# Row sums of the last two row groups taken from the transposed blocks, with a new load schedule, PSUM pair use and tail order

A Trainium2 kernel in raw Bass, reviewed for correctness before it was run.

## The reference

~~~python
import numpy as np
import jax
import jax.numpy as jnp
def _softmax(x, axis=-1):
    return jax.nn.softmax(x, axis=axis)
def _gelu(x):
    return jax.nn.gelu(x, approximate=True)
def _silu(x):
    return jax.nn.silu(x)
def _sigmoid(x):
    return jax.nn.sigmoid(x)
def _layernorm(x, axis=-1, eps=1e-05):
    m = jnp.mean(x, axis=axis, keepdims=True)
    v = jnp.var(x, axis=axis, keepdims=True)
    return (x - m) / jnp.sqrt(v + eps)
def _scatter_add(tgt, idx, src, axis=0):
    return tgt.at[idx].add(src)
def _segment_sum(src, seg, n):
    return jax.ops.segment_sum(src, seg, n)
kernel_name = 'mk_adj_resnorm_d1_adj_r2_9b4b28'
def setup_inputs(seed: int=0):
    np.random.seed(seed)
    _w = jnp.asarray
    def _rec_inputs():
        import jax
        import jax.numpy as jnp
        _gk = jax.random.key(seed)
        x = -0.0005207 + 1.001 * jax.random.normal(jax.random.fold_in(_gk, 1), (4096, 128), jnp.float32)
        _a = jax.random.bernoulli(jax.random.fold_in(_gk, 2), 0.000976562, (4096, 4096))
        _a = jnp.logical_or(_a, jnp.eye(4096, dtype=bool))
        _af = _a.astype(jnp.float32)
        _af = _af * jax.random.uniform(jax.random.fold_in(_gk, 3), (4096, 4096), jnp.float32, 0.05, 1)
        adj = _af
        return (x, adj)
    x, adj = _rec_inputs()
    def _L0_gnn_setup():
        import jax, jax.numpy as jnp
        import numpy as np
        N, IN_DIM, HID = (4096, 128, 128)
        def _gcn_layer(x, adj, W, b):
            d_inv_sqrt = (jnp.sum(adj, axis=1) + 1e-09) ** (-0.5)
            msg = d_inv_sqrt[:, None] * adj * d_inv_sqrt[None, :] @ x
            return jax.nn.relu(msg @ W + b)
        key = jax.random.key(seed)
        ks = jax.random.split(key, 9)
        feature_x = jax.random.normal(ks[0], (N, IN_DIM), dtype=jnp.float32)
        spatial_x = jax.random.normal(ks[1], (N, IN_DIM), dtype=jnp.float32)
        adj = jax.random.uniform(ks[2], (N, N), dtype=jnp.float32)
        s_in = 1.0 / np.sqrt(IN_DIM)
        s_hid = 1.0 / np.sqrt(2 * HID)
        W_f = jax.random.uniform(ks[3], (IN_DIM, HID), dtype=jnp.float32, minval=-s_in, maxval=s_in)
        b_f = jax.random.uniform(ks[4], (HID,), dtype=jnp.float32, minval=-s_in, maxval=s_in)
        W_s = jax.random.uniform(ks[5], (IN_DIM, HID), dtype=jnp.float32, minval=-s_in, maxval=s_in)
        b_s = jax.random.uniform(ks[6], (HID,), dtype=jnp.float32, minval=-s_in, maxval=s_in)
        W_att = jax.random.uniform(ks[7], (2 * HID, 1), dtype=jnp.float32, minval=-s_hid, maxval=s_hid)
        b_att = jax.random.uniform(ks[8], (1,), dtype=jnp.float32, minval=-s_hid, maxval=s_hid)
        return {'feature_x': feature_x, 'spatial_x': spatial_x, 'adj': adj, 'W_f': W_f, 'b_f': b_f, 'W_s': W_s, 'b_s': b_s, 'W_att': W_att, 'b_att': b_att}
    _L0_gnn_all = _L0_gnn_setup()
    _L0_gnn_in = {k: v for k, v in _L0_gnn_all.items() if k in ('spatial_x', 'W_f', 'b_f', 'W_s', 'b_s', 'W_att', 'b_att')}
    del _L0_gnn_all
    return {'x': x, 'adj': adj, 'L0_gnn_spatial_x': _L0_gnn_in['spatial_x'], 'L0_gnn_W_f': _L0_gnn_in['W_f'], 'L0_gnn_b_f': _L0_gnn_in['b_f'], 'L0_gnn_W_s': _L0_gnn_in['W_s'], 'L0_gnn_b_s': _L0_gnn_in['b_s'], 'L0_gnn_W_att': _L0_gnn_in['W_att'], 'L0_gnn_b_att': _L0_gnn_in['b_att']}
def reference(x, adj, L0_gnn_spatial_x, L0_gnn_W_f, L0_gnn_b_f, L0_gnn_W_s, L0_gnn_b_s, L0_gnn_W_att, L0_gnn_b_att):
    import jax
    import jax.numpy as jnp
    def _L0_gnn_ref(feature_x, spatial_x, adj, W_f, b_f, W_s, b_s, W_att, b_att):
        import jax, jax.numpy as jnp
        import numpy as np
        N, IN_DIM, HID = (4096, 128, 128)
        def _gcn_layer(x, adj, W, b):
            d_inv_sqrt = (jnp.sum(adj, axis=1) + 1e-09) ** (-0.5)
            msg = d_inv_sqrt[:, None] * adj * d_inv_sqrt[None, :] @ x
            return jax.nn.relu(msg @ W + b)
        H_f = _gcn_layer(feature_x, adj, W_f, b_f)
        H_s = _gcn_layer(spatial_x, adj, W_s, b_s)
        H_cat = jnp.concatenate([H_f, H_s], axis=1)
        attn = jax.nn.sigmoid(H_cat @ W_att + b_att)
        return attn * H_f + (1.0 - attn) * H_s
    x = _layernorm(x + _L0_gnn_ref(x, L0_gnn_spatial_x, adj, L0_gnn_W_f, L0_gnn_b_f, L0_gnn_W_s, L0_gnn_b_s, L0_gnn_W_att, L0_gnn_b_att), axis=-1)
    return x
_drawn_inputs = setup_inputs
def setup_inputs(seed=0):
    import zlib
    import numpy as np
    out = dict(_drawn_inputs(seed))
    spreads = {}
    factors = {'L0_gnn_b_f': 3.271, 'L0_gnn_b_s': 2.998, 'L0_gnn_W_att': 5.685}
    for name, (base, spread) in spreads.items():
        noise = np.random.default_rng([zlib.crc32(name.encode()), seed]).standard_normal(out[name].shape)
        drawn = base * np.exp(spread * noise) if base else spread * noise
        out[name] = jnp.asarray(drawn.astype(out[name].dtype))
    for name, factor in factors.items():
        out[name] = (out[name] * factor).astype(out[name].dtype)
    return out
~~~

## The kernel before

This version passed the check below.

~~~python
from contextlib import ExitStack
import concourse.bass as bass
from concourse import mybir
ALU = mybir.AluOpType
ACT = mybir.ActivationFunctionType
AX = mybir.AxisListType
F32 = mybir.dt.float32
F32R = mybir.dt.float32r
P = 128
IB = 512
GT = 4
RAWS = 3
SPLITS = 3
NATS = 3
YRING = 8
ROWS = 12
def plan(T):
    G = T // GT
    runs, items = [], []
    def spread(gs, tiles):
        new = [len(runs) + i for i in range(len(gs))]
        runs.extend((g, tiles, i) for i, g in enumerate(gs))
        items.extend([(e, t) for e in new] for t in tiles)
    def column(gs, tiles):
        new = [len(runs) + i for i in range(len(gs))]
        runs.extend((g, tiles, i % 4) for i, g in enumerate(gs))
        blocks = [(e, t) for e in new for t in tiles]
        items.extend(blocks[i:i + 4] for i in range(0, len(blocks), 4))
    low_gs, high_gs = list(range(4)), list(range(4, G))
    for tiles in ([0, 1], [2, 3]):
        spread(low_gs, tiles)
        column(high_gs, tiles)
    for s in range(1, G - 2):
        tiles = list(range(s * GT, (s + 1) * GT))
        if s <= 2:
            spread(low_gs, tiles)
            column(high_gs, tiles)
        else:
            column(low_gs + high_gs, tiles)
    first = len(runs)
    s6, s7 = list(range((G - 2) * GT, (G - 1) * GT)), list(range((G - 1) * GT, T))
    runs.extend((g, s6 + s7, g % 3) for g in range(G))
    order = [(0, s6), (1, s6), (0, s7), (1, s7)] + [(g, s) for g in range(2, G) for s in (s6, s7)]
    items.extend([(first + g, t) for t in s] for g, s in order)
    return runs, items
def build(nc, At, adj, xs_in, W_f, W_s, b_f, b_s, W_att, b_att, out):
    N = adj.shape[0]
    F = W_f.shape[0]
    H = W_f.shape[1]
    H2 = 2 * H
    T = N // P
    G = T // GT
    assert F == P and H == P and T % GT == 0 and G == 8
    runs, items = plan(T)
    K = len(items)
    FINAL = K - 2 * G
    FIRST_LAST = len(runs) - G
    BLK = GT * IB
    assert K == T * G // GT
    def sweeps(k):
        order, i = [], 0
        while i < GT:
            n = i
            while n < GT and items[k][n][0] == items[k][i][0]:
                n += 1
            order += [(j, half) for half in range(2) for j in range(i, n)]
            i = n
        return order
    done_no, last_signal, end_item = {}, {}, {}
    for k in range(K):
        for j, half in sweeps(k):
            e, t = items[k][j]
            if t == runs[e][1][-1]:
                done_no[e, half] = len(done_no) + 1
                last_signal[k] = ("half", len(done_no))
                end_item[e] = k
        j, half = sweeps(k)[-1]
        e, t = items[k][j]
        if t != runs[e][1][-1]:
            last_signal[k] = ("early", 1 + sum(s == "early" for s, n in last_signal.values()))
    evac_order = sorted(range(len(runs)), key=lambda e: done_no[e, 0])
    evac_no = {e: i for i, e in enumerate(evac_order)}
    ends = [end_item[FIRST_LAST + g] for g in range(G)]
    def same_pair_before(e):
        return max((evac_no[d] for d in range(e) if runs[d][2] == runs[e][2]), default=None)
    def same_group_before(e):
        return max((evac_no[d] for d in range(e) if runs[d][0] == runs[e][0]), default=None)
    STEADY = 12
    halves = {k: [] for k in range(K)}
    for k, r in [(0, 0), (1, 1), (4, 2), (5, 3), (8, 4), (9, 5), (10, 6), (11, 7)]:
        halves[k] = [(r, 0), (r, 1)]
    n, k = 16, STEADY
    while n < 2 * T:
        for _ in range(2 if (k - STEADY) % 3 == 0 else 1):
            if n < 2 * T:
                halves[k].append((n // 2, n % 2))
                n += 1
        k += 1
    def y_position(r):
        whole = next(k for k in range(K) if (r, 1) in halves[k])
        s = r // GT
        if s < 2:
            return whole
        free = (s - 1) * G + 2 + (r % GT if s < G - 1 else 0)
        return max(whole, free)
    y_at = {k: [] for k in range(K)}
    for r in range(T):
        y_at[y_position(r)].append(r)
    H_F, H_S, H_ALL = slice(0, H), slice(H, H2), slice(0, H2)
    DIF = slice(H2, H2 + F)
    L_MIX, L_JOIN, L_NORM = 3, 4, 6
    TAIL = G - 1
    PAIRS = [range(u, u + 2) for u in range((G - 1) * GT, T, 2)]
    def group_at(k, lag):
        return next((g for g in range(G) if FINAL + (ends[g] - FINAL) + lag == k), None)
    At_v = At.rearrange("(k p c) -> k p c", p=P, c=BLK)
    adj_v = adj.rearrange("(r p) (h c) -> r h p c", p=P, h=2)
    adj_q = adj.rearrange("(r p) (q c) -> r q p c", p=P, q=4)
    xs_v = xs_in.rearrange("(m p t f) -> m p t f", p=P, t=GT, f=H2)
    out_v = out.rearrange("(r p) f -> r p f", p=P)
    bf_v = b_f.rearrange("(a h) -> a h", a=1).to_broadcast([P, H])
    bs_v = b_s.rearrange("(a h) -> a h", a=1).to_broadcast([P, H])
    watt_v = W_att.rearrange("h a -> a h").to_broadcast([P, H2])
    batt_v = b_att.rearrange("(a h) -> a h", a=1).to_broadcast([P, 1])
    with ExitStack() as ctx:
        def sb(name, shape, dt=F32):
            return ctx.enter_context(nc.sbuf_tensor(name, shape, dt))
        def ps(name, shape, dt=F32):
            return ctx.enter_context(nc.psum_tensor(name, shape, dt))
        def sem(name):
            return ctx.enter_context(nc.semaphore(name))
        raw = sb("raw", [P, RAWS, BLK])
        nat = sb("nat", [P, NATS, N // 2])
        Ah = sb("Ah", [P, SPLITS, BLK], F32R)
        Al = sb("Al", [P, SPLITS, BLK], F32R)
        acc = sb("acc", [P, G, 2, IB])
        Yh = sb("Yh", [P, YRING, H2], F32R)
        Yl = sb("Yl", [P, YRING, H2], F32R)
        xs = sb("xs", [P, T, H2])
        rs = sb("rs", [P, T, 2])
        rs0 = sb("rs0", [P, 6])
        dg = sb("dg", [P, T])
        D = sb("D", [P, T])
        mhalf = sb("mhalf", [P, GT])
        epsc = sb("epsc", [P, GT])
        Wfs = sb("Wfs", [P, H2])
        bias = sb("bias", [P, H2])
        watt = sb("watt", [P, H2])
        batt = sb("batt", [P, 1])
        fin = sb("fin", [P, ROWS, H2 + F])
        lg = sb("lg", [P, T])
        att = sb("att", [P, T])
        st6 = sb("st6", [P, 6])
        mv = sb("mv", [P, T, 2])
        vare = sb("vare", [P, T])
        rstd = sb("rstd", [P, T])
        shift = sb("shift", [P, T])
        less = sb("less", [P, T])
        zero = sb("zero", [P, GT])
        sums = ps("sums", [P, 4, 2, IB])
        raw_in = [sem(f"raw_in{i}") for i in range(RAWS)]
        raw0_in = [sem(f"raw0_in{i}") for i in range(GT)]
        raw1_in = [sem(f"raw1_in{i}") for i in range(GT)]
        nat_in = [sem(f"nat_in{i}") for i in range(NATS)]
        nat0_in = [sem(f"nat0_in{i}") for i in range(4)]
        x_first = sem("x_first")
        xs_sem = [sem(f"xs_in{i}") for i in range(G)]
        const_in = sem("const_in")
        pool_const = sem("pool_const")
        rs_act = sem("rs_act")
        rs_dve = sem("rs_dve")
        part_ok = sem("part_ok")
        dg_ok = sem("dg_ok")
        D_ok = sem("D_ok")
        Yh_ok = sem("Yh_ok")
        Yl_ok = sem("Yl_ok")
        high_ok = sem("high_ok")
        low_ok = sem("low_ok")
        early_done = sem("early_done")
        half_done = sem("half_done")
        evac_ok = sem("evac_ok")
        w_ok = sem("w_ok")
        z_ok = sem("z_ok")
        relu_ok = sem("relu_ok")
        dif_ok = sem("dif_ok")
        res_ok = sem("res_ok")
        hw_ok = sem("hw_ok")
        logit_ok = sem("logit_ok")
        dlogit_ok = sem("dlogit_ok")
        gate_ok = sem("gate_ok")
        y_ok = sem("y_ok")
        stats_ok = sem("stats_ok")
        aggr_ok = sem("aggr_ok")
        vare_ok = sem("vare_ok")
        rstd_ok = sem("rstd_ok")
        less_ok = sem("less_ok")
        shift_ok = sem("shift_ok")
        norm_ok = sem("norm_ok")
        stored = sem("stored")
        block = ctx.enter_context(nc.Block())
        def item_done(eng, k):
            which, n = last_signal[k]
            eng.wait_ge(half_done if which == "half" else early_done, n)
        def raw_here(eng, k, piece):
            if k == 0:
                eng.wait_ge(raw0_in[piece], 16)
            elif k == 1:
                eng.wait_ge(raw1_in[piece], 16)
            else:
                slot = k % RAWS
                before = 1 if slot < 2 else 0
                eng.wait_ge(raw_in[slot], 16 * (k // RAWS + 1 - before))
        def pieces(k):
            return [(i, i + 1) for i in range(GT)] if k < 2 else [(0, GT)]
        def nat_here(eng, n):
            slot = n % NATS
            before = 1 if slot < 2 else 0
            eng.wait_ge(nat_in[slot], 16 * (n // NATS + 1 - before))
        def rows_summed(eng, n):
            if n < 2:
                eng.wait_ge(rs_act, 1 + n)
                eng.wait_ge(rs_dve, 1 + n)
            else:
                eng.wait_ge(rs_act, n + 1)
        @block.sync
        def _(sp):
            def load_item(k):
                if k >= RAWS:
                    sp.wait_ge(low_ok, GT * (k - RAWS + 1))
                if k < 2:
                    for i in range(GT):
                        sp.dma_start(raw[:, k, i * IB:(i + 1) * IB],
                                     At_v[k, :, i * IB:(i + 1) * IB]).then_inc((raw0_in, raw1_in)[k][i], 16)
                else:
                    sp.dma_start(raw[:, k % RAWS, :], At_v[k]).then_inc(raw_in[k % RAWS], 16)
            def load_half(r, h):
                n = 2 * r + h
                if r == 0:
                    for q in (2 * h, 2 * h + 1):
                        sp.dma_start(nat[:, h, (q % 2) * (N // 4):(q % 2 + 1) * (N // 4)],
                                     adj_q[0, q]).then_inc(nat0_in[q], 16)
                    return
                if n >= NATS:
                    rows_summed(sp, n - NATS)
                sp.dma_start(nat[:, n % NATS, :], adj_v[r, h]).then_inc(nat_in[n % NATS], 16)
            def load_x(m):
                sp.dma_start(xs[:, m * GT:(m + 1) * GT, :], xs_v[m]).then_inc(xs_sem[m], 16)
            for k in range(K):
                for r, h in halves[k]:
                    load_half(r, h)
                if k == 0:
                    sp.dma_start(xs[:, 0:1, :], xs_v[0, :, 0:1, :]).then_inc(x_first, 16)
                if k == 1:
                    sp.dma_start(xs[:, 1:GT, :], xs_v[0, :, 1:GT, :]).then_inc(xs_sem[0], 16)
                load_item(k)
                if k == 6:
                    load_x(1)
                if k % G == G - 1 and k // G + 2 < G:
                    load_x(k // G + 2)
                if k == 3 * G:
                    sp.dma_start(Wfs[:, 0:H], W_f).then_inc(const_in, 16)
                    sp.dma_start(Wfs[:, H:H2], W_s).then_inc(const_in, 16)
                    sp.dma_start(bias[:, 0:H], bf_v).then_inc(const_in, 16)
                    sp.dma_start(bias[:, H:H2], bs_v).then_inc(const_in, 16)
                    sp.dma_start(watt[:, :], watt_v).then_inc(const_in, 16)
                    sp.dma_start(batt[:, :], batt_v).then_inc(const_in, 16)
            for r in range(T):
                sp.wait_ge(norm_ok, r + 1)
                sp.dma_start(out_v[r], xs[:, r, 0:F]).then_inc(stored, 16)
            sp.wait_ge(stored, 16 * T)
        @block.tensor
        def _(pe):
            def block_of(k, j, half):
                e, t = items[k][j]
                g, tiles, pair = runs[e]
                first, last = t == tiles[0], t == tiles[-1]
                to = sums[:, pair, half, :]
                hs = slice(half * H, (half + 1) * H)
                cols = slice(j * IB, (j + 1) * IB)
                high, low = Ah[:, k % SPLITS, cols], Al[:, k % SPLITS, cols]
                pe.matmul(to, Yh[:, t % YRING, hs], high, start=first, stop=False)
                pe.matmul(to, Yl[:, t % YRING, hs], high, start=False, stop=False)
                mm = pe.matmul(to, Yh[:, t % YRING, hs], low, start=False, stop=last)
                if last:
                    mm.then_inc(half_done, 1)
                return mm
            def weigh(g):
                pe.wait_ge(evac_ok, 2 * (evac_no[FIRST_LAST + g] + 1))
                if g >= 1:
                    pe.wait_ge(z_ok, GT * g)
                for q in range(GT):
                    for half in range(2):
                        mm = pe.matmul(sums[:, 3, q // 2, (q % 2) * H2 + half * H:(q % 2) * H2 + (half + 1) * H],
                                       acc[:, g, half, q * P:(q + 1) * P],
                                       Wfs[:, half * H:(half + 1) * H], start=True, stop=True)
                    mm.then_inc(w_ok, 1)
            started = set()
            for k in range(K):
                pe.wait_ge(Yl_ok, max(t for e, t in items[k]) + 1)
                if k == FINAL:
                    pe.wait_ge(const_in, 16 * 6)
                if k >= 2:
                    pe.wait_ge(low_ok, GT * (k + 1))
                for step, (j, half) in enumerate(sweeps(k)):
                    if step == GT and group_at(k, 1) is not None:
                        weigh(group_at(k, 1))
                    if k < 2 and half == 0:
                        pe.wait_ge(low_ok, GT * k + j + 1)
                    e = items[k][j][0]
                    if e not in started:
                        started.add(e)
                        if same_pair_before(e) is not None:
                            pe.wait_ge(evac_ok, 2 * (same_pair_before(e) + 1))
                    mm = block_of(k, j, half)
                if last_signal[k][0] == "early":
                    mm.then_inc(early_done, 1)
            weigh(TAIL)
        @block.vector
        def _(dve):
            def low(k):
                if k >= SPLITS:
                    item_done(dve, k - SPLITS)
                for a, b in pieces(k):
                    raw_here(dve, k, a)
                    dve.wait_ge(high_ok, GT * k + b)
                    dve.tensor_tensor(Al[:, k % SPLITS, a * IB:b * IB], raw[:, k % RAWS, a * IB:b * IB],
                                      Ah[:, k % SPLITS, a * IB:b * IB],
                                      ALU.subtract).then_inc(low_ok, b - a)
                    if k < 2 and a == 0:
                        y_low(k)
            def y_low(r):
                dve.wait_ge(Yh_ok, r + 1)
                dve.wait_ge(D_ok, r + 1)
                if r >= YRING:
                    item_done(dve, 8 * (r // GT - 1) - 1)
                dve.scalar_tensor_tensor(out=Yl[:, r % YRING, :], in0=xs[:, r, :], scalar=D[:, r:r + 1],
                                         in1=Yh[:, r % YRING, :].bitcast(F32), op0=ALU.mult,
                                         op1=ALU.subtract).then_inc(Yl_ok, 1)
            def evacuate(e):
                g, tiles, pair = runs[e]
                for half in range(2):
                    dve.wait_ge(half_done, done_no[e, half])
                    if same_group_before(e) is None:
                        dve.tensor_copy(acc[:, g, half, :], sums[:, pair, half, :]).then_inc(evac_ok, 1)
                    else:
                        dve.wait_ge(evac_ok, 2 * same_group_before(e) + half + 1)
                        dve.tensor_tensor(acc[:, g, half, :], sums[:, pair, half, :], acc[:, g, half, :],
                                          ALU.add).then_inc(evac_ok, 1)
            def affine(r):
                q = r % GT
                dve.wait_ge(w_ok, 2 * (r // 2 + 1))
                if r == 0:
                    dve.wait_ge(const_in, 16 * 6)
                if r >= ROWS:
                    dve.wait_ge(y_ok, r - ROWS + 1)
                dve.scalar_tensor_tensor(out=fin[:, r % ROWS, H_ALL],
                                         in0=sums[:, 3, q // 2, (q % 2) * H2:(q % 2 + 1) * H2],
                                         scalar=D[:, r:r + 1], in1=bias[:, :], op0=ALU.mult,
                                         op1=ALU.add).then_inc(z_ok, 1)
            def tail_logit(r):
                dve.wait_ge(relu_ok, r + 1)
                dve.wait_ge(dif_ok, r + 1)
                dve.wait_ge(res_ok, r + 1)
                dve.scalar_tensor_tensor(out=fin[:, r % ROWS, H_ALL], in0=fin[:, r % ROWS, H_ALL], scalar=0.0,
                                         in1=watt[:, :], op0=ALU.add, op1=ALU.mult,
                                         accum_out=lg[:, r:r + 1]).then_inc(dlogit_ok, 1)
            def join(r):
                dve.wait_ge(gate_ok, r + 1)
                dve.wait_ge(dif_ok, r + 1)
                dve.wait_ge(res_ok, r + 1)
                dve.scalar_tensor_tensor(out=xs[:, r, 0:F], in0=fin[:, r % ROWS, DIF], scalar=att[:, r:r + 1],
                                         in1=xs[:, r, 0:F], op0=ALU.mult, op1=ALU.add).then_inc(y_ok, 1)
                dve.wait_ge(y_ok, r + 1)
                if r >= 1:
                    dve.wait_ge(aggr_ok, r)
                dve.bn_stats(st6[:, :], xs[:, r, 0:F]).then_inc(stats_ok, 1)
                dve.wait_ge(stats_ok, r + 1)
                dve.bn_aggr(mv[:, r, :], st6[:, :]).then_inc(aggr_ok, 1)
            def of_group(g):
                return range(g * GT, (g + 1) * GT)
            for q in (1, 3):
                dve.wait_ge(nat0_in[q], 16)
                dve.tensor_reduce(rs0[:, q:q + 1], nat[:, q // 2, N // 4:N // 2], AX.X,
                                  ALU.add).then_inc(rs_dve, 1)
            for k in range(K + 1):
                ended = [e for e in evac_order if end_item[e] == k - 2]
                if len(ended) == GT:
                    evacuate(ended.pop(0))
                if k < K:
                    low(k)
                    for r in y_at[k]:
                        if r >= 2:
                            y_low(r)
                for e in ended:
                    evacuate(e)
                g = group_at(k, L_JOIN)
                if g is not None:
                    for r in of_group(g):
                        join(r)
                g = group_at(k, L_MIX)
                if g is not None:
                    for r in of_group(g):
                        affine(r)
            evacuate(evac_order[-1])
            join(T - 2 * GT)
            join(T - 2 * GT + 1)
            for r in of_group(TAIL):
                affine(r)
            join(T - 2 * GT + 2)
            join(T - 2 * GT + 3)
            for r in of_group(TAIL):
                tail_logit(r)
            for r in of_group(TAIL):
                join(r)
        @block.scalar
        def _(act):
            def high(k):
                if k >= SPLITS:
                    item_done(act, k - SPLITS)
                for a, b in pieces(k):
                    raw_here(act, k, a)
                    act.activation(Ah[:, k % SPLITS, a * IB:b * IB], raw[:, k % RAWS, a * IB:b * IB],
                                   ACT.Copy).then_inc(high_ok, b - a)
                    if k < 2 and a == 0:
                        y_high(k)
            def row_sum(r, h):
                n = 2 * r + h
                if r == 0:
                    act.wait_ge(nat0_in[2 * h], 16)
                    act.activation(nat[:, h, 0:N // 4], nat[:, h, 0:N // 4], ACT.Copy,
                                   accum_out=rs0[:, 2 * h:2 * h + 1]).then_inc(rs_act, 1)
                    return
                nat_here(act, n)
                act.activation(nat[:, n % NATS, :], nat[:, n % NATS, :], ACT.Copy,
                               accum_out=rs[:, r, h:h + 1]).then_inc(rs_act, 1)
            def y_high(r):
                act.wait_ge(D_ok, r + 1)
                if r == 0:
                    act.wait_ge(x_first, 16)
                else:
                    act.wait_ge(xs_sem[r // GT], 16)
                if r >= YRING:
                    item_done(act, 8 * (r // GT - 1) - 1)
                act.activation(Yh[:, r % YRING, :], xs[:, r, :], ACT.Copy,
                               scale=D[:, r:r + 1]).then_inc(Yh_ok, 1)
            def relu(r):
                act.wait_ge(z_ok, r + 1)
                act.activation(fin[:, r % ROWS, H_ALL], fin[:, r % ROWS, H_ALL], ACT.Relu).then_inc(relu_ok, 1)
            def logits(r):
                act.wait_ge(hw_ok, r + 1)
                act.activation(fin[:, r % ROWS, H_ALL], fin[:, r % ROWS, H_ALL], ACT.Copy,
                               accum_out=lg[:, r:r + 1]).then_inc(logit_ok, 1)
            def gate(rows):
                a, b = rows[0], rows[-1] + 1
                if a < T - GT:
                    act.wait_ge(logit_ok, b)
                else:
                    act.wait_ge(dlogit_ok, b - (T - GT))
                act.activation(att[:, a:b], lg[:, a:b], ACT.Sigmoid, bias=batt[:, :]).then_inc(gate_ok, b - a)
            def normalise(r):
                act.wait_ge(shift_ok, r + 1)
                act.activation(xs[:, r, 0:F], xs[:, r, 0:F], ACT.Identity,
                               bias=shift[:, r:r + 1], scale=rstd[:, r:r + 1]).then_inc(norm_ok, 1)
            def of_group(g):
                return range(g * GT, (g + 1) * GT)
            for k in range(K + 2):
                if k < K:
                    for r, h in halves[k]:
                        row_sum(r, h)
                    high(k)
                    for r in y_at[k]:
                        if r >= 2:
                            y_high(r)
                if k == FINAL:
                    act.wait_ge(const_in, 16 * 6)
                g = group_at(k, L_JOIN)
                if g is not None:
                    for r in of_group(g):
                        logits(r)
                    gate(of_group(g))
                g = group_at(k, L_NORM)
                if g is not None:
                    for r in of_group(g):
                        normalise(r)
                g = group_at(k, L_MIX)
                if g is not None:
                    for r in of_group(g):
                        relu(r)
            for r in of_group(TAIL):
                relu(r)
            for r in of_group(TAIL - 1):
                normalise(r)
            for rows in PAIRS:
                gate(rows)
            for r in of_group(TAIL):
                normalise(r)
        @block.gpsimd
        def _(pool):
            def degree(r):
                rows_summed(pool, 2 * r + 1)
                pool.tensor_scalar(dg[:, r:r + 1], rs[:, r, 0:1], rs[:, r, 1:2], 1e-9,
                                   ALU.add, ALU.add).then_inc(dg_ok, 1)
                pool.wait_ge(dg_ok, r + 1)
                pool.tensor_tensor(D[:, r:r + 1], dg[:, r:r + 1], mhalf[:, 0:1], ALU.pow).then_inc(D_ok, 1)
            def degree_of_first():
                rows_summed(pool, 0)
                pool.tensor_scalar(rs0[:, 4:5], rs0[:, 0:1], rs0[:, 1:2], 1e-9,
                                   ALU.add, ALU.add).then_inc(part_ok, 1)
                rows_summed(pool, 1)
                pool.wait_ge(part_ok, 1)
                pool.tensor_scalar(dg[:, 0:1], rs0[:, 2:3], rs0[:, 3:4], rs0[:, 4:5],
                                   ALU.add, ALU.add).then_inc(dg_ok, 1)
                pool.wait_ge(dg_ok, 1)
                pool.tensor_tensor(D[:, 0:1], dg[:, 0:1], mhalf[:, 0:1], ALU.pow).then_inc(D_ok, 1)
            def mix(r):
                f = fin[:, r % ROWS, :]
                pool.wait_ge(relu_ok, r + 1)
                pool.tensor_tensor(f[:, DIF], f[:, H_F], f[:, H_S], ALU.subtract).then_inc(dif_ok, 1)
                pool.tensor_tensor(xs[:, r, 0:F], xs[:, r, 0:F], f[:, H_S], ALU.add).then_inc(res_ok, 1)
                if r < T - GT:
                    pool.wait_ge(dif_ok, r + 1)
                    pool.wait_ge(res_ok, r + 1)
                    pool.tensor_tensor(f[:, H_ALL], f[:, H_ALL], watt[:, :], ALU.mult).then_inc(hw_ok, 1)
            def deviation(rows):
                a, b = rows[0], rows[-1] + 1
                pool.wait_ge(aggr_ok, b)
                pool.tensor_tensor(vare[:, a:b], mv[:, a:b, 1], epsc[:, 0:b - a], ALU.add).then_inc(vare_ok, b - a)
                pool.tensor_tensor(less[:, a:b], zero[:, 0:b - a], mv[:, a:b, 0], ALU.subtract).then_inc(less_ok, b - a)
                pool.wait_ge(vare_ok, b)
                pool.tensor_tensor(rstd[:, a:b], vare[:, a:b], mhalf[:, 0:b - a], ALU.pow).then_inc(rstd_ok, b - a)
                pool.wait_ge(rstd_ok, b)
                pool.wait_ge(less_ok, b)
                pool.tensor_tensor(shift[:, a:b], less[:, a:b], rstd[:, a:b], ALU.mult).then_inc(shift_ok, b - a)
            pool.memset(mhalf[:, :], -0.5).then_inc(pool_const, 1)
            pool.memset(epsc[:, :], 1e-5).then_inc(pool_const, 1)
            pool.memset(zero[:, :], 0.0).then_inc(pool_const, 1)
            pool.wait_ge(pool_const, 3)
            degree_of_first()
            for r in range(1, T):
                degree(r)
            pool.wait_ge(const_in, 16 * 6)
            for g in range(G):
                if g >= 1 and g < TAIL:
                    deviation(range((g - 1) * GT, g * GT))
                for r in range(g * GT, (g + 1) * GT):
                    mix(r)
            deviation(range((TAIL - 1) * GT, TAIL * GT))
            for rows in PAIRS:
                deviation(rows)
def kernel(**inputs):
    import numpy as np
    import concourse.bacc as bacc
    from concourse.bass_utils import run_bass_kernel_spmd
    nc = bacc.Bacc("TRN2", target_bir_lowering=False, num_devices=1)
    adj = np.ascontiguousarray(inputs["adj"])
    T = adj.shape[0] // P
    runs, items = plan(T)
    At = np.empty((len(items), P, GT, IB), adj.dtype)
    for k, blocks in enumerate(items):
        for j, (e, t) in enumerate(blocks):
            g = runs[e][0]
            At[k, :, j, :] = adj[g * IB:(g + 1) * IB, t * P:(t + 1) * P].T
    both = np.concatenate([inputs["x"], inputs["L0_gnn_spatial_x"]], axis=1)
    both = both.reshape(T // GT, GT, P, -1).transpose(0, 2, 1, 3)
    arrays = {"in_At": At.reshape(-1), "in_adj": adj, "in_xs": np.ascontiguousarray(both).reshape(-1)}
    for name in ["W_f", "W_s", "b_f", "b_s", "W_att", "b_att"]:
        arrays[f"in_{name}"] = np.ascontiguousarray(inputs[f"L0_gnn_{name}"])
    args = [nc.dram_tensor(name, a.shape, F32, kind="ExternalInput").ap() for name, a in arrays.items()]
    args.append(nc.dram_tensor("out", inputs["x"].shape, F32, kind="ExternalOutput").ap())
    build(nc, *args)
    return run_bass_kernel_spmd(nc, [arrays], core_ids=[0]).results[0]["out"]
~~~

## The change

The change cuts the second read of `adj`. For the last eight row tiles, only the last quarter of each row is still loaded in natural layout. The other three quarters are summed on GpSimd from the transposed blocks already in `raw`, then folded across partitions by a small matmul with `ones`. Natural-layout loads become a flat list of parts spread over the items. The stage before the last runs on three PSUM pairs so that pair 3 is free for the fold, and the tail of the vector, scalar and GpSimd work is reordered to shorten the finish.

~~~diff
--- before.py
+++ after.py
@@ -20,24 +20,24 @@
     def spread(gs, tiles):
         new = [len(runs) + i for i in range(len(gs))]
         runs.extend((g, tiles, i) for i, g in enumerate(gs))
         items.extend([(e, t) for e in new] for t in tiles)
-    def column(gs, tiles):
+    def column(gs, tiles, pairs=4):
         new = [len(runs) + i for i in range(len(gs))]
-        runs.extend((g, tiles, i % 4) for i, g in enumerate(gs))
+        runs.extend((g, tiles, i % pairs) for i, g in enumerate(gs))
         blocks = [(e, t) for e in new for t in tiles]
         items.extend(blocks[i:i + 4] for i in range(0, len(blocks), 4))
     low_gs, high_gs = list(range(4)), list(range(4, G))
     for tiles in ([0, 1], [2, 3]):
         spread(low_gs, tiles)
         column(high_gs, tiles)
     for s in range(1, G - 2):
         tiles = list(range(s * GT, (s + 1) * GT))
-        if s <= 2:
+        if s < G - 3:
             spread(low_gs, tiles)
             column(high_gs, tiles)
         else:
-            column(low_gs + high_gs, tiles)
+            column(high_gs[2:] + low_gs + high_gs[:2], tiles, 3)
     first = len(runs)
     s6, s7 = list(range((G - 2) * GT, (G - 1) * GT)), list(range((G - 1) * GT, T))
     runs.extend((g, s6 + s7, g % 3) for g in range(G))
     order = [(0, s6), (1, s6), (0, s7), (1, s7)] + [(g, s) for g in range(2, G) for s in (s6, s7)]
@@ -84,33 +84,41 @@
     def same_pair_before(e):
         return max((evac_no[d] for d in range(e) if runs[d][2] == runs[e][2]), default=None)
     def same_group_before(e):
         return max((evac_no[d] for d in range(e) if runs[d][0] == runs[e][0]), default=None)
-    STEADY = 12
-    halves = {k: [] for k in range(K)}
+    BY_COLUMN = [G - 2, G - 1]
+    FULL = (G - 2) * GT
+    parts = {k: [] for k in range(K)}
     for k, r in [(0, 0), (1, 1), (4, 2), (5, 3), (8, 4), (9, 5), (10, 6), (11, 7)]:
-        halves[k] = [(r, 0), (r, 1)]
-    n, k = 16, STEADY
-    while n < 2 * T:
-        for _ in range(2 if (k - STEADY) % 3 == 0 else 1):
-            if n < 2 * T:
-                halves[k].append((n // 2, n % 2))
-                n += 1
-        k += 1
+        parts[k] = [2 * r, 2 * r + 1]
+    for n in range(16, 2 * FULL):
+        parts[max(12, n - 5) if n < 2 * (FULL - GT) else n - 8].append(n)
+    for i in range(2 * GT):
+        parts[FINAL - 5 + i // 2].append(2 * FULL + i)
+    def tile_of(n):
+        return n // 2 if n < 2 * FULL else FULL + n - 2 * FULL
+    def last_part(r):
+        return 2 * r + 1 if r < FULL else 2 * FULL + r - FULL
+    def summed_blocks(k):
+        return [j for j, (e, t) in enumerate(items[k]) if k < FINAL and runs[e][0] in BY_COLUMN]
+    def blocks_summed(k):
+        return sum(len(summed_blocks(i)) for i in range(k + 1))
+    COLLECT = FINAL - 6
     def y_position(r):
-        whole = next(k for k in range(K) if (r, 1) in halves[k])
+        whole = next(k for k in range(K) if last_part(r) in parts[k])
         s = r // GT
         if s < 2:
             return whole
-        free = (s - 1) * G + 2 + (r % GT if s < G - 1 else 0)
+        free = (s - 1) * G + 2
         return max(whole, free)
     y_at = {k: [] for k in range(K)}
     for r in range(T):
         y_at[y_position(r)].append(r)
     H_F, H_S, H_ALL = slice(0, H), slice(H, H2), slice(0, H2)
     DIF = slice(H2, H2 + F)
-    L_MIX, L_JOIN, L_NORM = 3, 4, 6
+    L_MIX, L_LOGIT, L_JOIN, L_NORM = 3, 5, 6, 8
     TAIL = G - 1
+    BY_DVE = T - 2 * GT
     PAIRS = [range(u, u + 2) for u in range((G - 1) * GT, T, 2)]
     def group_at(k, lag):
         return next((g for g in range(G) if FINAL + (ends[g] - FINAL) + lag == k), None)
     At_v = At.rearrange("(k p c) -> k p c", p=P, c=BLK)
@@ -138,8 +146,10 @@
         Yl = sb("Yl", [P, YRING, H2], F32R)
         xs = sb("xs", [P, T, H2])
         rs = sb("rs", [P, T, 2])
         rs0 = sb("rs0", [P, 6])
+        S = sb("S", [P, len(BY_COLUMN), IB])
+        ones = sb("ones", [P, 1])
         dg = sb("dg", [P, T])
         D = sb("D", [P, T])
         mhalf = sb("mhalf", [P, GT])
         epsc = sb("epsc", [P, GT])
@@ -169,8 +179,11 @@
         pool_const = sem("pool_const")
         rs_act = sem("rs_act")
         rs_dve = sem("rs_dve")
         part_ok = sem("part_ok")
+        block_sum_ok = sem("block_sum_ok")
+        collected = sem("collected")
+        column_ok = sem("column_ok")
         dg_ok = sem("dg_ok")
         D_ok = sem("D_ok")
         Yh_ok = sem("Yh_ok")
         Yl_ok = sem("Yl_ok")
@@ -215,40 +228,43 @@
         def nat_here(eng, n):
             slot = n % NATS
             before = 1 if slot < 2 else 0
             eng.wait_ge(nat_in[slot], 16 * (n // NATS + 1 - before))
-        def rows_summed(eng, n):
+        def part_summed(eng, n):
+            eng.wait_ge(rs_act, n + 1)
             if n < 2:
-                eng.wait_ge(rs_act, 1 + n)
                 eng.wait_ge(rs_dve, 1 + n)
-            else:
-                eng.wait_ge(rs_act, n + 1)
         @block.sync
         def _(sp):
             def load_item(k):
                 if k >= RAWS:
                     sp.wait_ge(low_ok, GT * (k - RAWS + 1))
+                    if summed_blocks(k - RAWS):
+                        sp.wait_ge(block_sum_ok, blocks_summed(k - RAWS))
                 if k < 2:
                     for i in range(GT):
                         sp.dma_start(raw[:, k, i * IB:(i + 1) * IB],
                                      At_v[k, :, i * IB:(i + 1) * IB]).then_inc((raw0_in, raw1_in)[k][i], 16)
                 else:
                     sp.dma_start(raw[:, k % RAWS, :], At_v[k]).then_inc(raw_in[k % RAWS], 16)
-            def load_half(r, h):
-                n = 2 * r + h
+            def load_part(n):
+                r = tile_of(n)
                 if r == 0:
-                    for q in (2 * h, 2 * h + 1):
-                        sp.dma_start(nat[:, h, (q % 2) * (N // 4):(q % 2 + 1) * (N // 4)],
+                    for q in (2 * n, 2 * n + 1):
+                        sp.dma_start(nat[:, n, (q % 2) * (N // 4):(q % 2 + 1) * (N // 4)],
                                      adj_q[0, q]).then_inc(nat0_in[q], 16)
                     return
                 if n >= NATS:
-                    rows_summed(sp, n - NATS)
-                sp.dma_start(nat[:, n % NATS, :], adj_v[r, h]).then_inc(nat_in[n % NATS], 16)
+                    part_summed(sp, n - NATS)
+                if r < FULL:
+                    sp.dma_start(nat[:, n % NATS, :], adj_v[r, n % 2]).then_inc(nat_in[n % NATS], 16)
+                else:
+                    sp.dma_start(nat[:, n % NATS, 0:N // 4], adj_q[r, 3]).then_inc(nat_in[n % NATS], 16)
             def load_x(m):
                 sp.dma_start(xs[:, m * GT:(m + 1) * GT, :], xs_v[m]).then_inc(xs_sem[m], 16)
             for k in range(K):
-                for r, h in halves[k]:
-                    load_half(r, h)
+                for n in parts[k]:
+                    load_part(n)
                 if k == 0:
                     sp.dma_start(xs[:, 0:1, :], xs_v[0, :, 0:1, :]).then_inc(x_first, 16)
                 if k == 1:
                     sp.dma_start(xs[:, 1:GT, :], xs_v[0, :, 1:GT, :]).then_inc(xs_sem[0], 16)
@@ -293,8 +309,17 @@
                         mm = pe.matmul(sums[:, 3, q // 2, (q % 2) * H2 + half * H:(q % 2) * H2 + (half + 1) * H],
                                        acc[:, g, half, q * P:(q + 1) * P],
                                        Wfs[:, half * H:(half + 1) * H], start=True, stop=True)
                     mm.then_inc(w_ok, 1)
+            def collect():
+                pe.wait_ge(block_sum_ok, blocks_summed(FINAL))
+                pe.wait_ge(evac_ok, 2 * (max(evac_no[e] for e in range(FIRST_LAST) if runs[e][2] == 3) + 1))
+                for i in range(len(BY_COLUMN)):
+                    for q in range(GT):
+                        c = i * GT + q
+                        mm = pe.matmul(sums[:, 3, 0, c:c + 1], S[:, i, q * P:(q + 1) * P], ones[:, :],
+                                       start=True, stop=True)
+                mm.then_inc(collected, 1)
             started = set()
             for k in range(K):
                 pe.wait_ge(Yl_ok, max(t for e, t in items[k]) + 1)
                 if k == FINAL:
@@ -313,8 +338,10 @@
                             pe.wait_ge(evac_ok, 2 * (same_pair_before(e) + 1))
                     mm = block_of(k, j, half)
                 if last_signal[k][0] == "early":
                     mm.then_inc(early_done, 1)
+                if k == COLLECT:
+                    collect()
             weigh(TAIL)
         @block.vector
         def _(dve):
             def low(k):
@@ -356,9 +383,9 @@
                 dve.scalar_tensor_tensor(out=fin[:, r % ROWS, H_ALL],
                                          in0=sums[:, 3, q // 2, (q % 2) * H2:(q % 2 + 1) * H2],
                                          scalar=D[:, r:r + 1], in1=bias[:, :], op0=ALU.mult,
                                          op1=ALU.add).then_inc(z_ok, 1)
-            def tail_logit(r):
+            def own_logit(r):
                 dve.wait_ge(relu_ok, r + 1)
                 dve.wait_ge(dif_ok, r + 1)
                 dve.wait_ge(res_ok, r + 1)
                 dve.scalar_tensor_tensor(out=fin[:, r % ROWS, H_ALL], in0=fin[:, r % ROWS, H_ALL], scalar=0.0,
@@ -381,36 +408,40 @@
             for q in (1, 3):
                 dve.wait_ge(nat0_in[q], 16)
                 dve.tensor_reduce(rs0[:, q:q + 1], nat[:, q // 2, N // 4:N // 2], AX.X,
                                   ALU.add).then_inc(rs_dve, 1)
-            for k in range(K + 1):
+            for k in range(K):
                 ended = [e for e in evac_order if end_item[e] == k - 2]
-                if len(ended) == GT:
+                while ended and (k < G or len(ended) == GT):
                     evacuate(ended.pop(0))
-                if k < K:
-                    low(k)
-                    for r in y_at[k]:
-                        if r >= 2:
-                            y_low(r)
-                for e in ended:
-                    evacuate(e)
+                low(k)
+                for r in y_at[k]:
+                    if r >= 2:
+                        y_low(r)
                 g = group_at(k, L_JOIN)
                 if g is not None:
                     for r in of_group(g):
                         join(r)
+                for e in ended:
+                    evacuate(e)
                 g = group_at(k, L_MIX)
                 if g is not None:
                     for r in of_group(g):
                         affine(r)
+            for r in of_group(TAIL - 2):
+                join(r)
+            for r in of_group(TAIL - 1):
+                affine(r)
+            for r in of_group(TAIL - 1):
+                own_logit(r)
+            for r in of_group(TAIL - 1)[:-1]:
+                join(r)
             evacuate(evac_order[-1])
-            join(T - 2 * GT)
-            join(T - 2 * GT + 1)
+            join(BY_DVE + GT - 1)
             for r in of_group(TAIL):
                 affine(r)
-            join(T - 2 * GT + 2)
-            join(T - 2 * GT + 3)
             for r in of_group(TAIL):
-                tail_logit(r)
+                own_logit(r)
             for r in of_group(TAIL):
                 join(r)
         @block.scalar
         def _(act):
@@ -422,18 +453,22 @@
                     act.activation(Ah[:, k % SPLITS, a * IB:b * IB], raw[:, k % RAWS, a * IB:b * IB],
                                    ACT.Copy).then_inc(high_ok, b - a)
                     if k < 2 and a == 0:
                         y_high(k)
-            def row_sum(r, h):
-                n = 2 * r + h
+            def row_sum(n):
+                r = tile_of(n)
                 if r == 0:
-                    act.wait_ge(nat0_in[2 * h], 16)
-                    act.activation(nat[:, h, 0:N // 4], nat[:, h, 0:N // 4], ACT.Copy,
-                                   accum_out=rs0[:, 2 * h:2 * h + 1]).then_inc(rs_act, 1)
+                    act.wait_ge(nat0_in[2 * n], 16)
+                    act.activation(nat[:, n, 0:N // 4], nat[:, n, 0:N // 4], ACT.Copy,
+                                   accum_out=rs0[:, 2 * n:2 * n + 1]).then_inc(rs_act, 1)
                     return
                 nat_here(act, n)
-                act.activation(nat[:, n % NATS, :], nat[:, n % NATS, :], ACT.Copy,
+                width, h = (N // 2, n % 2) if r < FULL else (N // 4, 0)
+                act.activation(nat[:, n % NATS, 0:width], nat[:, n % NATS, 0:width], ACT.Copy,
                                accum_out=rs[:, r, h:h + 1]).then_inc(rs_act, 1)
+            def column_sums():
+                act.wait_ge(collected, 1)
+                act.activation(rs[:, FULL:T, 1], sums[:, 3, 0, 0:T - FULL], ACT.Copy).then_inc(column_ok, 1)
             def y_high(r):
                 act.wait_ge(D_ok, r + 1)
                 if r == 0:
                     act.wait_ge(x_first, 16)
@@ -451,30 +486,31 @@
                 act.activation(fin[:, r % ROWS, H_ALL], fin[:, r % ROWS, H_ALL], ACT.Copy,
                                accum_out=lg[:, r:r + 1]).then_inc(logit_ok, 1)
             def gate(rows):
                 a, b = rows[0], rows[-1] + 1
-                if a < T - GT:
+                if a < BY_DVE:
                     act.wait_ge(logit_ok, b)
                 else:
-                    act.wait_ge(dlogit_ok, b - (T - GT))
+                    act.wait_ge(dlogit_ok, b - BY_DVE)
                 act.activation(att[:, a:b], lg[:, a:b], ACT.Sigmoid, bias=batt[:, :]).then_inc(gate_ok, b - a)
             def normalise(r):
                 act.wait_ge(shift_ok, r + 1)
                 act.activation(xs[:, r, 0:F], xs[:, r, 0:F], ACT.Identity,
                                bias=shift[:, r:r + 1], scale=rstd[:, r:r + 1]).then_inc(norm_ok, 1)
             def of_group(g):
                 return range(g * GT, (g + 1) * GT)
-            for k in range(K + 2):
-                if k < K:
-                    for r, h in halves[k]:
-                        row_sum(r, h)
-                    high(k)
-                    for r in y_at[k]:
-                        if r >= 2:
-                            y_high(r)
+            for k in range(K):
+                for n in parts[k]:
+                    row_sum(n)
+                high(k)
+                if k == COLLECT + 3:
+                    column_sums()
+                for r in y_at[k]:
+                    if r >= 2:
+                        y_high(r)
                 if k == FINAL:
                     act.wait_ge(const_in, 16 * 6)
-                g = group_at(k, L_JOIN)
+                g = group_at(k, L_LOGIT)
                 if g is not None:
                     for r in of_group(g):
                         logits(r)
                     gate(of_group(g))
@@ -485,8 +521,18 @@
                 g = group_at(k, L_MIX)
                 if g is not None:
                     for r in of_group(g):
                         relu(r)
+            for r in of_group(TAIL - 2):
+                logits(r)
+            gate(of_group(TAIL - 2))
+            for r in of_group(TAIL - 1):
+                relu(r)
+            for r in of_group(TAIL - 3):
+                normalise(r)
+            gate(of_group(TAIL - 1))
+            for r in of_group(TAIL - 2):
+                normalise(r)
             for r in of_group(TAIL):
                 relu(r)
             for r in of_group(TAIL - 1):
                 normalise(r)
@@ -496,29 +542,39 @@
                 normalise(r)
         @block.gpsimd
         def _(pool):
             def degree(r):
-                rows_summed(pool, 2 * r + 1)
+                part_summed(pool, last_part(r))
+                if r >= FULL:
+                    pool.wait_ge(column_ok, 1)
                 pool.tensor_scalar(dg[:, r:r + 1], rs[:, r, 0:1], rs[:, r, 1:2], 1e-9,
                                    ALU.add, ALU.add).then_inc(dg_ok, 1)
                 pool.wait_ge(dg_ok, r + 1)
                 pool.tensor_tensor(D[:, r:r + 1], dg[:, r:r + 1], mhalf[:, 0:1], ALU.pow).then_inc(D_ok, 1)
             def degree_of_first():
-                rows_summed(pool, 0)
+                part_summed(pool, 0)
                 pool.tensor_scalar(rs0[:, 4:5], rs0[:, 0:1], rs0[:, 1:2], 1e-9,
                                    ALU.add, ALU.add).then_inc(part_ok, 1)
-                rows_summed(pool, 1)
+                part_summed(pool, 1)
                 pool.wait_ge(part_ok, 1)
                 pool.tensor_scalar(dg[:, 0:1], rs0[:, 2:3], rs0[:, 3:4], rs0[:, 4:5],
                                    ALU.add, ALU.add).then_inc(dg_ok, 1)
                 pool.wait_ge(dg_ok, 1)
                 pool.tensor_tensor(D[:, 0:1], dg[:, 0:1], mhalf[:, 0:1], ALU.pow).then_inc(D_ok, 1)
+            def sum_block(k, j):
+                g = runs[items[k][j][0]][0] - BY_COLUMN[0]
+                n = blocks_summed(k - 1) + summed_blocks(k).index(j)
+                raw_here(pool, k, j)
+                if n >= 1:
+                    pool.wait_ge(block_sum_ok, n)
+                pool.tensor_tensor(S[:, g, :], S[:, g, :], raw[:, k % RAWS, j * IB:(j + 1) * IB],
+                                   ALU.add).then_inc(block_sum_ok, 1)
             def mix(r):
                 f = fin[:, r % ROWS, :]
                 pool.wait_ge(relu_ok, r + 1)
                 pool.tensor_tensor(f[:, DIF], f[:, H_F], f[:, H_S], ALU.subtract).then_inc(dif_ok, 1)
                 pool.tensor_tensor(xs[:, r, 0:F], xs[:, r, 0:F], f[:, H_S], ALU.add).then_inc(res_ok, 1)
-                if r < T - GT:
+                if r < BY_DVE:
                     pool.wait_ge(dif_ok, r + 1)
                     pool.wait_ge(res_ok, r + 1)
                     pool.tensor_tensor(f[:, H_ALL], f[:, H_ALL], watt[:, :], ALU.mult).then_inc(hw_ok, 1)
             def deviation(rows):
@@ -533,19 +589,28 @@
                 pool.tensor_tensor(shift[:, a:b], less[:, a:b], rstd[:, a:b], ALU.mult).then_inc(shift_ok, b - a)
             pool.memset(mhalf[:, :], -0.5).then_inc(pool_const, 1)
             pool.memset(epsc[:, :], 1e-5).then_inc(pool_const, 1)
             pool.memset(zero[:, :], 0.0).then_inc(pool_const, 1)
-            pool.wait_ge(pool_const, 3)
+            pool.memset(S[:, :, :], 0.0).then_inc(pool_const, 1)
+            pool.memset(ones[:, :], 1.0).then_inc(pool_const, 1)
+            pool.wait_ge(pool_const, 5)
             degree_of_first()
-            for r in range(1, T):
-                degree(r)
+            for k in range(FINAL + 1):
+                for r in range(1, T):
+                    if last_part(r) in parts[k]:
+                        degree(r)
+                for j in summed_blocks(k):
+                    sum_block(k, j)
             pool.wait_ge(const_in, 16 * 6)
             for g in range(G):
-                if g >= 1 and g < TAIL:
+                if g == TAIL:
                     deviation(range((g - 1) * GT, g * GT))
                 for r in range(g * GT, (g + 1) * GT):
                     mix(r)
-            deviation(range((TAIL - 1) * GT, TAIL * GT))
+                if 1 <= g < TAIL - 1:
+                    deviation(range((g - 1) * GT, g * GT))
+                if g == TAIL - 2:
+                    deviation(range(g * GT, (g + 1) * GT))
             for rows in PAIRS:
                 deviation(rows)
 def kernel(**inputs):
     import numpy as np
~~~

## The check

The check is the build for the chip, then a run in the instruction-level simulator with its race detector on. The run must end, and the outputs must be finite and agree with the reference within bounds. The ways it can end:

A. it passes
B. a data race: two accesses to the same memory (SBUF, PSUM or DRAM) that nothing orders, a PSUM bank conflict among them
C. a semaphore race: a wait that different increments can meet, or an increment or clear that is not ordered with a wait and can change what the wait sees
D. deadlock or hang: instructions wait on each other for ever, whether the build finds the cycle, the simulator stops, or the run times out
E. NaN or inf turns up in an output or on the way
F. wrong values: finite, but they differ from the reference by more than the check allows
G. a read of memory that was never written or still holds another tile's data, or an access out of bounds
H. the build refuses the kernel: no space, an operand or instruction that the hardware rules do not allow, or a check of the builder such as low-precision accumulation
I. the chip stops the program with an error

## The review, before the run

Sizes: T=32, G=8, K=64, FINAL=48, FULL=24, COLLECT=42.

**Part schedule and `nat` slots (least trust).** The line is `parts[max(12, n - 5) if n < 2 * (FULL - GT) else n - 8].append(n)`. It puts n=37, 38, 39 at k=32, 33, 34. It also puts n=40, 41, 42 at k=32, 33, 34. The order on SP and ACT is therefore 37, 40, 38, 41, 39, 42, 43. `part_summed` still waits `rs_act >= n + 1`, which assumes ascending order.

- Load 40 (slot 1) waits for 38 increments. Part 37 gives the 38th, so this is safe.
- Load 41 (slot 2) waits for 39. Part 40 gives the 39th, while part 38, the current owner of slot 2, gives the 40th.
- SP thus issues the DMA of 41 into `nat[:, 2, :]` while 38 may be in flight and ACT has not summed it. Nothing orders the two DMA writes, nor 41's write against ACT's in-place `activation` on that slot. The Trainium skill's DMA page says two DMAs on one queue are not ordered.
- Load 42 over 39 in slot 0 has the same fault.
- `nat_in[2]` then has two DMAs in flight, and ACT's wait for 16*13 can be met by a mix of their increments.

**Degree order.** GpSimd walks k and picks `last_part(r) in parts[k]`. Part 41 is at k=33 and part 39 at k=34, so the order is r=18, 20, 19. In `degree(20)`, `dg_ok` reaches 20 and `pool.wait_ge(dg_ok, r + 1)` wants 21. The missing increment belongs to `degree(19)`, later on the same engine. GpSimd stops, and ACT then stops in `y_high(19)`.

**Second wait cycle.** `y_position(24)` is max(43, 42)=43, so ACT runs `y_high(24)` at k=43 and waits `D_ok >= 25`. `degree(24)` waits `column_ok`, which ACT signals only in `column_sums()` at k=45. That hangs even with the parts in order.

The slot 2 overlap comes before both hangs: `degree(20)` needs `rs_act >= 42`, which comes after part 41 was loaded and summed.

**Checked and found safe**
- `S`: 48 blocks (24 tiles, two groups). Each add waits `block_sum_ok >= n`, and the memset is covered by `pool_const >= 5`.
- `raw` reuse: `load_item` waits both `low_ok` and `block_sum_ok` for k-3.
- PSUM pair 3: run 47 is its last user, and `collect` waits `evac_ok >= 96`. `weigh(0)` follows ACT's read through `column_ok`, `D_ok` and `Yl_ok`.
- `collect` maths: rows 3072 onward, columns 0..3071 from `S`, the last quarter from `adj_q[r, 3]`. Column c matches tile 24+c.
- Repeated `start=True` in one bank clears bits but keeps data, and each output has its own column. `weigh` already relies on this.
- Pairs in the last stages: every reuse waits on `same_pair_before`, and the evacuation order stays ascending.
- Evacuating before `low(k)` for k<8 needs only PE items up to k-2, whose inputs are issued earlier.
- `Yh`/`Yl` ring: tile 28 reuses tile 20's slot after item 47.
- Tail: in-loop lags plus the trailing calls cover every group once in affine, logits, join and normalise.
- SBUF: about 207.5 KB per partition against the roughly 208 KiB the skill's SBUF page gives as usable.
- Numerics: fp32 adds and an fp32 matmul by ones, well within normal bounds.

The version cannot pass. The open question is which fault is reported first. With the detector on during the run, the overlapping accesses to `nat` slot 2 occur before GpSimd blocks. The memory write of part 41 also precedes its semaphore increment.

A 0.01, B 0.52, C 0.17, D 0.27, E 0.00, F 0.01, G 0.01, H 0.01, I 0.00

Forecast: B

## The result

The version failed with a data race.

~~~text
RaceCondition: Single-core race (core 0)
WRITE(nat) without proper synchronization with prior op WRITE(nat) that updates nat_in2 to 208, but this WRITE only waited on nat_in2 >= 192. Both are SDMA packets (numbered per (queue, engine) ring, over the whole run, in the order their producers registered them): prior is packets on HWDGE queue of SP (qSPDynamicHW) engines 0,1,2,3,4,5,6,7,8,9,10,11,12,13,14,15 (#93 on engine 0); current is packets on HWDGE queue of SP (qSPDynamicHW) engines 0,1,2,3,4,5,6,7,8,9,10,11,12,13,14,15 (#94 on engine 0): same ring (engine 0), but no packet from #93 up to (not including) #94 carries DMB or WB, and a [cut]
Prior Instruction I-220 :  SP DMACopy wait:S[rs_act]>=36 out=[dt.float32@nat_set+4096:[[6144, 128], [1, 2048]]] in=[dt.float32@in_adj_set+9961472:[[4096, 128], [1, 2048]]] queue=qSPDynamicHW mode=Copy oob_is_err=True cce_op=AluOpType.bypass single_packet=False ant_dge_precooked=True  update:S[nat_in2]+=16
Current Instruction I-222 :  SP DMACopy wait:S[rs_act]>=39 out=[dt.float32@nat_set+4096:[[6144, 128], [1, 2048]]] in=[dt.float32@in_adj_set+10487808:[[4096, 128], [1, 2048]]] queue=qSPDynamicHW mode=Copy oob_is_err=True cce_op=AluOpType.bypass single_packet=False ant_dge_precooked=True  update:S[nat_in2]+=16
~~~

## The repair

A later version passed the same check. Against the failing version:

~~~diff
--- before.py
+++ after.py
@@ -91,7 +91,7 @@
     for k, r in [(0, 0), (1, 1), (4, 2), (5, 3), (8, 4), (9, 5), (10, 6), (11, 7)]:
         parts[k] = [2 * r, 2 * r + 1]
     for n in range(16, 2 * FULL):
-        parts[max(12, n - 5) if n < 2 * (FULL - GT) else n - 8].append(n)
+        parts[max(12, n - 5) if n < 36 else 31 + (n - 36) * 8 // 11].append(n)
     for i in range(2 * GT):
         parts[FINAL - 5 + i // 2].append(2 * FULL + i)
     def tile_of(n):
@@ -109,7 +109,7 @@
         if s < 2:
             return whole
         free = (s - 1) * G + 2
-        return max(whole, free)
+        return max(whole, free) if r < FULL else max(whole, free, COLLECT + 3)
     y_at = {k: [] for k in range(K)}
     for r in range(T):
         y_at[y_position(r)].append(r)
~~~

## Which parts matter

Each of these was run through the same check:

- only the part of the repair at lines 94 to 94 (from `parts[max(12, n - 5) if n < 2 * (FULL - GT) else n - 8].append(n)`) of the failing version: deadlocked ("DeadlockException: Deadlock detected! / simulate(): machine quiescent with 7 timeline(s) still parked — deadlock: /   core 0 I-1600: parked on SemWait { wait: SyncWait { sync_type: semaphore, id: 140, ant_name: Some("low_ok"), wait_mode: sem_ge_imm, wait_value: Some(180), wait_reg: None }, receive_overhead_ns: 12 }")
- only the part of the repair at lines 112 to 112 (from `return max(whole, free)`) of the failing version: failed with a data race, as before

## Why

**The fault.** The cause is the part schedule, `parts[max(12, n - 5) if n < 2 * (FULL - GT) else n - 8].append(n)`. With GT=4 and FULL=24 the branch switches at n=40. Parts 37, 38 and 39 go to k=32, 33 and 34, and parts 40, 41 and 42 go to the same three trips. Both SP (`for n in parts[k]: load_part(n)`) and ACT (`row_sum(n)`) therefore run 37, 40, 38, 41, 39, 42.

The reuse guard assumes ascending order. `load_part` calls `part_summed(sp, n - NATS)`, which waits `rs_act >= n - 2`. That count stands for "part n-3 is summed" if the parts are summed in ascending order; out of order it need not.

**How the message arises.** Parts 38 and 41 both use slot 2 of `nat`.

- The prior write reads `in_adj` at 9961472 = 2432 * 4096. That is row 2432, so tile 19, first half, part 38. Its wait `rs_act >= 36` is 38 - 2.
- The current write reads at 10487808 = 2560 * 4096 + 2048. That is tile 20, second half, part 41. Its wait `rs_act >= 39` is 41 - 2.
- Parts 0 to 37 give 38 increments, part 40 gives the 39th, and part 38 gives only the 40th.

So part 41's load may start before ACT has summed part 38, or even waited for it. By the 39th increment ACT's last wait on slot 2 was for part 35, `nat_in[2] >= 16 * 12 = 192`. Part 38 raises the semaphore to 208. Those are the two numbers in the message. Both DMAs sit on one SP queue, and the tool notes that no packet between them carries a barrier. By the same count, part 42 over part 39 in slot 0 is exposed too; the message shown does not name that pair.

**The repair, line 94.** The new expression is `31 + (n - 36) * 8 // 11` from n=36 on. It gives k = 31, 31, 32, 33, 33, 34, 35, 36, 36, 37, 38, 39 for n = 36 to 47, never decreasing. Parts run in ascending order again, and `rs_act >= n - 2` is reached exactly by part n-3's own increment. This is a cure: the wait is unchanged and now means what it says. The run with only this line reported a deadlock in place of the race.

It also restores the GpSimd order. In the failing version `degree(20)` came at k=33 and `degree(19)` at k=34, on the same engine. `degree(20)` would wait `dg_ok >= 21` with only 20 increments given before it. No run isolated that hang (not run).

**The repair, line 112.** It has nothing to do with the race: with it alone the run raced as before. It removes a second, independent fault, which the line-94-only run exposed.

- In ACT's code, `y_high(24)` stands at k = max(43, 42) = 43, and `column_sums()` stands later, at `COLLECT + 3` = 45.
- In GpSimd's code, `degree(24)` stands at k=43 and waits `column_ok` before it raises `D_ok`.
- ACT waits in `y_high(24)` for `D_ok >= 25`. GpSimd waits in `degree(24)` for ACT's later `column_sums()`.

DVE then stops in `y_low(24)` with `low_ok` at 4 * 44 = 176. The printed wait for 180 fits PE at item 44. The message names no engine, and SP's `load_item(47)` uses the same value. By count, SP is already held at part 53 on `rs_act >= 51`.

The new floor `COLLECT + 3` puts `y_high(24)` in trip 45, where `column_sums()` comes first.

**Not settled.** No run shows whether the mixed increments on `nat_in[2]` would also be reported as a semaphore race.

## On a chip

The race could also do harm on a chip: the Trainium skill's page "DMA: Bandwidth & Descriptors" says DMAs on the same queue are not ordered, and no wait holds part 41's load until ACT has summed part 38, so part 41 could overwrite slot 2 too early and give a wrong row sum for tile 19. By the code's own waits the failing version would also hang in the `degree` order, so a wrong output might never be stored. No run on a chip is shown.

## The review in hindsight

The review forecast B and named the reported pair: part 41 written into `nat[:, 2, :]` over part 38. The deciding step was to evaluate the schedule expression on both sides of its switch at n=40 and list the merged order "37, 40, 38, 41, 39, 42, 43". It then counted which part supplies each `rs_act` increment: the 39th comes from part 40 and the 40th from part 38. The tool's `rs_act>=36`, `rs_act>=39` and 192 against 208 agree with that count.

It also settled the choice between B and D correctly. `degree(20)` first needs `rs_act >= 42`, which comes after part 41 was loaded and summed, so the overlap precedes both hangs it had found.

Its second wait cycle, `y_high(24)` at k=43 against `column_sums()` at k=45, was described as hanging "even with the parts in order". The run with only line 94 repaired deadlocked, as that predicts. No real flaw shows in the steps that led to the forecast.

## What to carry to other kernels

When a wait uses a running count to mean "item n is finished", any change to the issue schedule must be checked for the order in which it finishes the items. Evaluate a piecewise schedule on both sides of each switch point and list the merged order before trusting `count >= n + 1`. Two DMA writes on one queue are not ordered by that queue, so reuse of a slot that another engine's compute reads needs a wait that cannot be met before the previous owner's consumer has finished. When one engine both needs and indirectly supplies a value, check that the supplying step comes first in its own code.
